# A change to a kernel

A Trainium2 kernel in raw Bass. Each change is traced through the code before it is run; then its result is given, and at the end why.

## The inputs

The reference program's inputs, by name, type and shape:

~~~text
x: float32 [16, 112, 256]
ctx_1024: float32 [16, 375, 256]
mask_1x1xSxS2_ik0: int32 [1, 1, 112, 375]
L0_attn_Wq: float32 [256, 256]
L0_attn_bq: float32 [256]
L0_attn_Wk: float32 [256, 256]
L0_attn_bk: float32 [256]
L0_attn_Wv: float32 [256, 256]
L0_attn_bv: float32 [256]
L0_attn_Wo: float32 [256, 256]
L0_attn_bo: float32 [256]
L0_attn_W_cross: float32 [16, 16, 16]
L0_attn_shift_weights: float32 [16, 8]
L0_attn_gate: float32 [16]
L0_xattn_w_q: float32 [256, 256]
L0_xattn_w_k: float32 [256, 256]
L0_xattn_w_v: float32 [256, 256]
L0_xattn_w_o: float32 [256, 256]
L0_ffn_w_gate: float32 [704, 256]
L0_ffn_w_up: float32 [704, 256]
L0_ffn_w_down: float32 [256, 704]
~~~

## The kernel

This version passes the check below. Parts that the changes do not touch are left out, as marked.

~~~python
from contextlib import ExitStack
import concourse.bass as bass
from concourse import mybir
F32 = mybir.dt.float32
# ... lines 5 to 11 stand in the diff
P = 128
B, S, D = 16, 112, 256
SC = 375
H, HD = 16, 16
PAIRS = H // 2
BIG = 2
GROUPS, GH = 4, 4
KC = 3
CK = P
KEYS = [min(CK, SC - c * CK) for c in range(KC)]
SCP = KC * CK
DT = D // P
HALF = P // 2
VW = 32
MS = 8
I = 704
IH = I // 2
IC = 6
ILAST = I - (IC - 1) * P
GU = 2 * I // P
BLK = 16
# ... lines 33 to 39 stand in the diff
PROB_ORDER = ["X0.0", "X1.0", "X0.1", "X1.1", "X0.2", "X1.2", "A0", "A1", "X2.0", "X3.0", "A2", "A3",
              "X2.1", "X3.1", "X2.2", "X3.2"]
MISC_ORDER = ["hT0", "hT1", "q", "down", "A.mT", "k", "X.xT", "v", "gate0", "up0", "gate1", "up1", "A.out",
              "A.att", "K0", "A.o", "X.out", "V0", "X.att", "K1", "A.xT", "V1", "X.mT", "X.o", "A.q", "V2"]
STAGES = {"front": 2, "selfa": 1, "context": 1, "cross": 0, "crosspv": -1, "ctail": -1, "ffn": -2, "ftail": -3}
STAGE_OF = {label: stage for stage, labels in (
    ("front", "q k v"), ("context", "K0 K1 V0 V1 V2"), ("ctail", "X.out X.att X.o"),
    ("ffn", "X.xT gate0 up0 gate1 up1"), ("ftail", "hT0 hT1 down")) for label in labels.split()}
# ... lines 48 to 54 stand in the diff
    if label[0] == "A":
        return "selfa"
    return "crosspv" if label[1].isdigit() and "." in label else "cross"
class Batch:
    def __init__(self, k, c):
        self.k, self.c = k, c
    def times(self, per, plus=0):
        n = per * self.c + plus
        return n if self.k is None else self.k * (2 * per) + n
    def round(self, per, plus=0):
        n = per * (self.c // 2) + plus
        return n if self.k is None else self.k * per + n
# ... lines 67 to 76 left out
class Ring:
    def __init__(self, order, full, taken, prep=False):
        self.order, self.full, self.taken = order, full, taken
        self.first, n = {}, 0
        self.labels = {}
        for ph in PHASES:
            if isinstance(ph, str):
                labels = PREP.get(ph, []) if prep else []
            else:
                live = stages(Batch(None, ph))
                labels = [x for x in order if stage_of(x) in live]
# ... lines 88 to 97 left out
    def wait_free(self, eng, slot, label, after=()):
        bank, _ = self.at(slot, label)
        need = {}
        for x, more in [(label, 0)] + [(x, 1) for x in after]:
            p, before = self.at(slot, x)
            static = self.at(Batch(None, slot.c) if isinstance(slot, Batch) else slot, x)[1] + more
            if p not in need or static > need[p][0]:
                need[p] = (static, before + more)
        for p, (static, count) in need.items():
            if static > 0:
                eng.wait_ge(self.taken[p], count)
        return bank
    def wait_full(self, eng, slot, label):
        bank, before = self.at(slot, label)
        eng.wait_ge(self.full[bank], before + 1)
        return bank
    def wait_taken(self, eng, slot, label):
        bank, before = self.at(slot, label)
        eng.wait_ge(self.taken[bank], before + 1)
class Chain:
    def __init__(self, sem, per):
        self.sem, self.per, self.n = sem, per, 0
    def done(self, ins):
        ins.then_inc(self.sem, 1)
        self.n += 1
    def wait(self, eng, batch):
        eng.wait_ge(self.sem, batch.times(self.per, self.n))
    def end(self):
        assert self.n == self.per, (self.sem, self.n, self.per)
        self.n = 0
def decoder_layer(nc, x, xT, ctxT, mask, wq, wkT, wvT, woT, bq, bk, bv, bo, wc, shift, gate,
                  xwqT, xwkT, xwvT, xwoT, wgu, wd, out):
    with ExitStack() as ctx:
        def sb(name, shape, dt=F32):
            return ctx.enter_context(nc.sbuf_tensor(name, shape, dt))
        def sem(name):
            return ctx.enter_context(nc.semaphore(name))
        ident = sb("ident", [P, P])
# ... lines 136 to 142 stand in the diff
        shift_a = sb("shift_a", [P, P], BF16)
        move_x = sb("move_x", [P, H, S], BF16)
        move_a = sb("move_a", [P, H, S], BF16)
# ... lines 146 to 151 left out
        woT_s = sb("woT_s", [P, DT, D])
        xwqT_s = sb("xwqT_s", [P, DT, D])
        xwkT_s = sb("xwkT_s", [P, DT, D])
        xwvT_s = sb("xwvT_s", [P, DT, D])
        xwoT_s = sb("xwoT_s", [P, DT, D])
# ... lines 157 to 163 stand in the diff
        gate_s = sb("gate_s", [P, DT])
        row_i = sb("row_i", [P, 1], I32)
        rowf_i = sb("rowf_i", [P, 2], I32)
# ... lines 167 to 179 left out
        wdT = sb("wdT", [P, IC, D])
        xT_s = sb("xT_s", [P, 2, DT, S])
# ... lines 182 to 190 stand in the diff
        xq_parts = sb("xq_parts", [P, 2, 2, DT, P], F16)
        xk_parts = sb("xk_parts", [P, 2, 2, DT, SCP], F16)
# ... lines 193 to 196 left out
        aV = sb("aV", [S, 2, H, VW])
# ... lines 198 to 200 left out
        junk = sb("junk", [S, 2, SC], BF16)
# ... lines 202 to 209 left out
        res = sb("res", [S, 3, D])
        stats = sb("stats", [S, 3, 6])
# ... lines 212 to 219 stand in the diff
        xqT = sb("xqT", [P, DT, S])
        th = sb("th", [S, 2, IH])
        gat = sb("gat", [S, 2, IH])
        hb = sb("hb", [S, I])
        hq = sb("hq", [S, I])
        hqT = sb("hqT", [P, IC, S])
# ... lines 226 to 236 stand in the diff
        aq_dram, ak_dram = scratch("aq_dram", P), scratch("ak_dram", P)
        xq_dram, xk_dram = scratch("xq_dram", P), scratch("xk_dram", SCP)
# ... lines 239 to 243 left out
        misc = [bank("misc0"), bank("misc1")]
        def pair(name):
            return [sem(f"{name}0"), sem(f"{name}1")]
# ... lines 247 to 253 stand in the diff
        y_out = pair("y_out")
        consts = sem("consts")
        rows = sem("rows")
        gate_exp = sem("gate_exp")
# ... lines 258 to 279 stand in the diff
            for i in range(-2, B + 3):
                slot(Batch(None, i))
                after(i)
        def wait_if(eng, s, value):
            if not (isinstance(value, int) and value <= 0):
                eng.wait_ge(s, value)
        @block.sync
        def _(sp):
            def prep():
                for t in range(DT):
                    heads = slice(t * (P // HD), (t + 1) * (P // HD))
                    sp.dma_start(shift_s[:, t, :], shift[heads, :].unsqueeze(1).to_broadcast([P // HD, HD, MS])).then_inc(w_mix, 16)
                    sp.dma_start(gate_s[:, t:t + 1], gate[heads, :].unsqueeze(1).to_broadcast([P // HD, HD, 1])).then_inc(w_mix, 16)
                sp.dma_start(wc_s[:], wc.rearrange("(t p) g -> p t g", p=P)).then_inc(w_mix, 16)
                sp.dma_start(wq_n[:], wq.rearrange("(t p) d -> p t d", p=P)).then_inc(w_mix, 16)
                sp.dma_start(bq_n[:], bq).then_inc(w_mix, 16)
                load_xT(Batch(None, 0))
# ... lines 297 to 303 stand in the diff
                load_x(Batch(None, 0))
                sp.dma_start(wgu_n[:], wgu.rearrange("(t p) d -> p t d", p=P)).then_inc(w_gu, 16)
            def after(i):
                if i != -2:
# ... lines 308 to 314 stand in the diff
            def load_xT(b):
                sp.dma_start(xT_s[:, b.par], xT.rearrange("(t p) s -> p t s", p=P)[:, :, bass.ds(b.times(S), S)]).then_inc(xT_in[b.par], 16)
            def load_x(b):
                sp.dma_start(x_s[:, b.par], x[bass.ds(b.times(S), S), :]).then_inc(x_in[b.par], 16)
            def load_ctx(b):
                sp.dma_start(ctxT_s[:, b.par], ctxT.rearrange("(t p) s -> p t s", p=P)[:, :, bass.ds(b.times(SC), SC)]).then_inc(ctx_in[b.par], 16)
            def put(b, parts, dram, out_sem, in_sem, key):
                wait_if(sp, in_sem[b.par], b.round(16))
                sp.nop(nofuse=True)
                for a in range(2):
                    src = parts[HALF * a:HALF * a + HALF, b.par].rearrange("p r t s -> p r (t s)")
# ... lines 326 to 336 left out
            def slot(i):
                live = stages(i)
# ... lines 339 to 343 left out
                if i.k is not None or 1 <= (i + 2).c < B:
# ... lines 345 to 348 left out
                    if i.k is not None or i.c >= 0:
                        miscs.wait_full(sp, i + -1, "V2")
                        sp.nop(nofuse=True)
# ... lines 352 to 361 stand in the diff
                    get(b, aq_dram, aQ, aq_out, aq_in, apv_done)
                if "ftail" in live:
                    b = live["ftail"]
                    sp.wait_ge(x_ready[2], b.times(1, 1))
                    sp.nop(nofuse=True)
                    sp.dma_start(out[bass.ds(b.times(S), S), :], y[:, b.par]).then_inc(y_out[b.par], 16)
                if "context" in live:
                    sp.wait_ge(xk_lo, live["context"].times(2, 2))
                    sp.nop(nofuse=True)
# ... lines 371 to 377 stand in the diff
            run(sp, prep, after, slot)
            for s in y_out:
# ... lines 380 to 383 left out
        def _(pool):
            def prep():
# ... lines 386 to 405 left out
                for tile in (move_x, move_a):
                    pool.affine_select(out=tile[:], in_=tile[:], compare_op=ALU.not_equal, fill=1.0, base=-H,
                                       pattern=[[0, H], [-1, S]], channel_multiplier=1).then_inc(consts, 1)
                pool.wait_ge(consts, 19)
                pool.memset(shift_a[0:H], 1.0).then_inc(consts, 1)
                pool.memset(half[:], -0.5).then_inc(consts, 1)
# ... lines 412 to 426 stand in the diff
                n, dst, done = (1, move_x, xdiag_ready) if cross else (0, move_a, adiag_ready)
                heads = slice(GH * g, GH * g + GH)
                pool.tensor_tensor(dst[0:H, heads, :], mT[:, n].unsqueeze(1).to_broadcast([H, GH, S]),
                                   negeye[:, heads].unsqueeze(2).to_broadcast([H, GH, S]), ALU.mult).then_inc(done, 1)
# ... lines 431 to 449 stand in the diff
                if ct:
                    power(1, ct)
# ... lines 452 to 458 stand in the diff
                return act.activation(dst, src, ACT.Identity, **kw)
            def prep():
                act.wait_ge(w_mix, 16 * 7)
                act.activation(sige[:], gate_s[:], ACT.Exp, scale=-1.0).then_inc(gate_exp, 1)
                m = miscs.wait_full(act, "prep", "wq")
# ... lines 464 to 469 stand in the diff
                    m = miscs.wait_full(act, f"after{i}", label)
                    if label[0] == "g":
                        n = min(2, GU - 2 * f) * P
                        copy(wguT[:, :, 2 * f * P:2 * f * P + n],
                             misc[m][:].rearrange("p (t o) -> p t o", t=DT)[:, :, 0:n]).then_inc(miscs.taken[m], 1)
# ... lines 475 to 481 left out
            def exp_self(i, b, g):
                m = probs.wait_full(act, i, f"A{g}")
                wait_if(act, apv_done, b.times(GROUPS, g - 1))
                act.activation(aP[:, g % 2], prob[m][0:S, 0:GH * S].rearrange("p (h q) -> p h q", h=GH),
                               ACT.Exp).then_inc(probs.taken[m], 1)
            def exp_cross(i, b, g, c):
                if c == 0:
                    wait_if(act, xpv_done, b.times(GROUPS, g - 1))
                m = probs.wait_full(act, i, f"X{g}.{c}")
# ... lines 491 to 503 stand in the diff
                copy(kcf[:, t], misc[m][:, 0:SC]).then_inc(miscs.taken[m], 1)
                miscs.wait_taken(act, i, f"K{t}")
                if t == 0:
                    wait_if(act, xk_out, b.times(64, -64))
                copy(xk_parts[:, b.par, 0, t, 0:SC], kcf[:, t]).then_inc(xk_hi, 1)
            def ctxv(i, b, c):
                m = miscs.wait_full(act, i, f"V{c}")
                wait_if(act, xpv_done, b.times(GROUPS, -GROUPS))
# ... lines 512 to 522 stand in the diff
            def pv_out(b, pv, pv_done, dst, ready):
                act.wait_ge(pv_done, b.times(GROUPS, GROUPS))
                copy(dst[:, b.par], pv[:, 0:GROUPS * S].rearrange("p (g q) -> p g q", g=GROUPS)).then_inc(ready, 1)
            def take(i, label, dst, n=DT):
                m = miscs.wait_full(act, i, label)
                copy(dst, misc[m][:, 0:n * S].rearrange("p (t s) -> p t s", t=n)).then_inc(miscs.taken[m], 1)
# ... lines 529 to 535 left out
            def slot(i):
                live = stages(i)
                fr, a, kv, c, p, ct, f, ft = (live.get(n) for n in STAGES)
# ... lines 539 to 552 left out
                if fr:
                    k_hi(i, fr)
                if p:
                    exp_cross(i, p, 0, 2)
# ... lines 557 to 562 stand in the diff
                if f:
                    tanh(i, f, 0)
# ... lines 565 to 586 left out
                if ct:
                    take(i, "X.att", xattT[:])
# ... lines 589 to 594 stand in the diff
                if c:
                    maxima(i, 1, "X.mT")
# ... lines 597 to 599 left out
                    ctxv(i, kv, 2)
            run(act, prep, turned_weights, slot)
# ... lines 602 to 629 stand in the diff
                last(dve.tensor_tensor(dst.rearrange("p (n k) -> p n k", k=BLK), t1.rearrange("p (n k) -> p n k", k=BLK),
                                       qscale[0:n, 0:nb].unsqueeze(2).to_broadcast([n, nb, BLK]), ALU.mult))
            count = [0]
            def step(ins):
                count[0] += 1
                ins.then_inc(prep_c, 1)
                dve.wait_ge(prep_c, count[0])
            def prep():
# ... lines 638 to 652 left out
                for t in range(DT):
# ... lines 654 to 656 left out
                    dve.tensor_tensor(blockdiag[:, t].rearrange("p a g n -> p a n g"),
                                      mix[:, t].unsqueeze(1).unsqueeze(1).to_broadcast([P, 2, GH, HD]),
                                      headsel[:].rearrange("p (a n) -> p a n", a=2).unsqueeze(3).to_broadcast([P, 2, GH, HD]),
                                      ALU.mult).then_inc(diag_ready, 1)
                m = miscs.wait_full(dve, "prep", "bq")
                dve.tensor_copy(bq_s[:], misc[m][:, 0:DT]).then_inc(miscs.taken[m], 1)
                miscs.wait_taken(dve, "prep", "bq")
                dve.wait_ge(w_qk, 16 * 5)
                dve.wait_ge(consts, 23)
# ... lines 666 to 671 stand in the diff
            def masks():
                dve.wait_ge(w_mask, 32)
                step(dve.tensor_scalar(maskbias[:], mask_i, 0, NEG, ALU.is_equal, ALU.mult))
                step(dve.memset(shift_x[:], 0.0))
# ... lines 676 to 683 stand in the diff
                    v, nb = wgu_n[:, 2 * f:2 * f + n].rearrange("p t d -> p (t d)"), n * D // BLK
                else:
                    v, nb = wd_n[:, f - 6], I // BLK
                if part is scale_blocks:
                    dve.wait_ge(w_gu if f < 6 else w_dn, 16)
# ... lines 689 to 694 left out
            def max_self(i, b, g):
                m = scores.wait_full(dve, i, f"A{g}")
                dve.tensor_reduce(amax[:, b.par, GH * g:GH * g + GH],
                                  score[m][0:S, 0:GH * S].rearrange("p (h k) -> p h k", h=GH),
                                  AX.X, ALU.max).then_inc(scores.taken[m], 1)
            def max_cross(i, b, pair):
                for h in HEAD_PAIRS[pair]:
                    m = scores.wait_full(dve, i, f"X{h}")
# ... lines 703 to 739 stand in the diff
                c_norm[n].done(dve.reciprocal(rsum[:, n], v[:, :, HD]))
                c_norm[n].wait(dve, b)
                dve.tensor_tensor(att[:, n], v[:, :, 0:HD], rsum[:, n].unsqueeze(2).to_broadcast([S, H, HD]),
                                  ALU.mult).then_inc(miscs.taken[m], 1)
                c_norm[n].end()
            def add_residual(i, n, label, add):
                m = miscs.wait_full(dve, i, label)
                dve.tensor_tensor(res[:, n], misc[m][0:S, 0:D], add, ALU.add).then_inc(miscs.taken[m], 1)
# ... lines 748 to 756 left out
            def layernorm(b, n, dst):
                dve.wait_ge(rstd_ready[n], b.times(1, 1))
                dve.tensor_scalar(dst, res[:, n], mv[:, n, 0:1], rstd[:, n], ALU.subtract,
                                  ALU.mult).then_inc(x_ready[n], 1)
            def quant_x(b, part):
                c = c_quant[0]
                if part is scale_blocks:
                    dve.wait_ge(x_ready[1], b.times(1, 1))
                part(x2[:, b.par], xq[:], 1.0, S, D // BLK, c.done, lambda: c.wait(dve, b),
                     lambda ins: ins.then_inc(xq_ready, 1))
                if part is round_blocks:
                    c.end()
# ... lines 769 to 785 left out
            def slot(i):
                live = stages(i)
                fr, a, kv, c, p, ct, f, ft = (live.get(n) for n in STAGES)
# ... lines 789 to 791 left out
                if f:
                    layernorm(f, 1, x2[:, f.par])
                    quant_x(f, scale_blocks)
# ... lines 795 to 822 stand in the diff
                if c:
# ... lines 824 to 841 left out
                    max_cross(i, c, 6)
# ... lines 843 to 848 stand in the diff
                if a:
# ... lines 850 to 858 stand in the diff
                if kv:
                    ctxk_lo(i, kv, 0)
                if f:
                    quant_h(f, 1, divide_blocks)
                if kv:
# ... lines 864 to 870 stand in the diff
                    moments(i, ct, 1, "X.o")
# ... lines 872 to 876 left out
        def _(pe):
            def prep():
# ... lines 879 to 881 left out
                for dt in range(DT):
                    for t in range(DT):
                        mm = pe.matmul(misc[m][:, dt * D + t * P:dt * D + (t + 1) * P], wq_n[:, t, dt * P:(dt + 1) * P],
# ... lines 885 to 887 left out
                for t in range(DT):
                    mm = pe.matmul(misc[m][:, t:t + 1], blockdiag[:, t].rearrange("p a g n -> p (a g n)"), bq_n[:, t:t + 1],
                                   start=True, stop=True)
                mm.then_inc(miscs.full[m], 1)
                miscs.wait_taken(pe, "prep", "wq")
                pe.wait_ge(w_qk, 16 * 5)
            def turn_weights(i):
# ... lines 895 to 900 stand in the diff
                    if label[0] == "g":
                        pe.wait_ge(wfq, f + 1)
                        for t in range(DT):
                            for n in range(min(2, GU - 2 * f)):
                                mm = pe.transpose(misc[m][:, t * D + n * P:t * D + (n + 1) * P],
# ... lines 906 to 909 left out
                    for c in range(2):
                        k = P if 2 * f + c < IC - 1 else ILAST
                        for t in range(DT):
                            mm = pe.transpose(misc[m][0:k, c * D + t * P:c * D + (t + 1) * P],
# ... lines 914 to 917 left out
            def scores_self(i, b, big):
# ... lines 919 to 925 left out
                for n in range(GH):
                    for a in range(2):
                        rows_ = slice(HALF * a, HALF * a + HALF)
                        mm = pe.matmul(score[m[a]][:, n * S:(n + 1) * S], aQ[rows_, b.par, DT * n + big, :],
# ... lines 930 to 987 left out
            def project(i, label, weightT, actT, n, after=()):
                m = miscs.wait_free(pe, i, label, after)
                for t in range(DT):
                    for c in range(DT):
                        mm = pe.matmul(misc[m][:, t * n:(t + 1) * n], weightT[:, c, t * P:(t + 1) * P], actT[:, c, :],
                                       start=(c == 0), stop=(c == DT - 1))
                mm.then_inc(miscs.full[m], 1)
            def project_rows(i, label, actT, weightT, rows_, cols, after=()):
                m = miscs.wait_free(pe, i, label, after)
                for c in range(DT):
                    mm = pe.matmul(misc[m][0:rows_, 0:cols], actT(c), weightT(c), start=(c == 0), stop=(c == DT - 1))
# ... lines 999 to 1007 left out
            def ctx_k(i, b, t):
# ... lines 1009 to 1011 left out
                for c in range(DT):
                    mm = pe.matmul(misc[m][:, 0:SC], xwkT_s[:, c, t * P:(t + 1) * P], ctxT_s[:, b.par, c, :],
                                   start=(c == 0), stop=(c == DT - 1))
                mm.then_inc(miscs.full[m], 1)
            def ctx_v(i, b, n):
                lo, k = n * CK, KEYS[n]
                project_rows(i, f"V{n}", lambda c: ctxT_s[:, b.par, c, lo:lo + k], lambda c: xwvT_s[:, c], k, D)
            def turn_out(i, b, label, src, ready):
                m = miscs.wait_free(pe, i, label)
                pe.wait_ge(ready, b.times(1, 1))
                for g in range(GROUPS):
                    mm = pe.transpose(misc[m][0:S, g * P:(g + 1) * P], src[:, b.par, g, :], ident[:])
                mm.then_inc(miscs.full[m], 1)
            def turn(i, label, src, chunks, free, after=()):
                m = miscs.wait_free(pe, i, label, after)
                for n, c in enumerate(chunks):
# ... lines 1028 to 1040 stand in the diff
            def down(i, b):
                m = miscs.wait_free(pe, i, "down", after=("hT0", "hT1"))
                for c in range(IC):
                    k = P if c < IC - 1 else ILAST
                    mm = pe.matmul(misc[m][0:S, 0:D], hqT[0:k, c, :], wdT[0:k, c, :], start=(c == 0), stop=(c == IC - 1))
                mm.then_inc(miscs.full[m], 1)
            def slot(i):
                live = stages(i)
                fr, a, kv, c, p, ct, f, ft = (live.get(n) for n in STAGES)
# ... lines 1050 to 1122 left out
                    scores_cross(i, c, 5)
                if a:
# ... lines 1125 to 1131 stand in the diff
                if c:
                    scores_cross(i, c, 6)
# ... lines 1134 to 1141 left out
                if ct:
                    turn(i, "X.att", att[:, 1].rearrange("p h d -> p (h d)"), range(DT), D, after=("X.out",))
# ... lines 1144 to 1150 stand in the diff
                    turn_max(i, c, "X.mT", xmax)
                if ct:
                    project_rows(i, "X.o", lambda c: xattT[:, c], lambda c: xwoT_s[:, c], S, D, after=("X.att",))
# ... lines 1154 to 1160 left out
def kernel(**inputs):
# ... lines 1162 to 1165 left out
    order = np.arange(D).reshape(2 * DT, GH, HD).transpose(0, 2, 1).reshape(D)
    laid = {
        "x": a["x"].reshape(B * S, D),
        "xT": a["x"].reshape(B * S, D).T,
# ... lines 1170 to 1176 stand in the diff
        "xwoT": a["L0_xattn_w_o"].T,
        "wgu": np.concatenate([a["L0_ffn_w_gate"], a["L0_ffn_w_up"]], axis=0), "wd": a["L0_ffn_w_down"],
# ... lines 1179 to 1189 left out
~~~

## The check

Each version is built for the chip and then run in the instruction-level simulator with its race detector on. The run must end, and the outputs must be finite and agree with the reference within bounds. A version can fail by a data race, a semaphore race, a deadlock, NaN or inf, wrong values, a read of memory that it has not written, or a refusal by the build. The simulator fills memory that was never written with NaN and refuses most reads of bytes that still belong to an earlier tile.

## Change 1, to the kernel above

~~~diff
--- before.py
+++ after.py
@@ -5,7 +5,7 @@
 BF16 = mybir.dt.bfloat16
 F16 = mybir.dt.float16
 I32 = mybir.dt.int32
-U32 = mybir.dt.uint32
+U16 = mybir.dt.uint16
 ALU = mybir.AluOpType
 ACT = mybir.ActivationFunctionType
 AX = mybir.AxisListType
@@ -33,7 +33,7 @@
 NEG = -1.0e30
 EPS = 1e-5
 SCALE = float(HD) ** -0.5
-TIE = 1.0 + 2.0 ** -22
+TIE = 1.0 - 2.0 ** -22
 ROUND = 0.75 * 2.0 ** 23
 HEAD_PAIRS = [(8 * g + n, 8 * g + 4 + n) for g in range(BIG) for n in range(GH)]
 SCORE_ORDER = ["A0", "A1", "A2", "A3"] + [f"X{h}" for heads in HEAD_PAIRS for h in heads]
@@ -48,7 +48,7 @@
 QUANT_AFTER = {-2: [0, 1]}
 QUANT_WITHIN = {-1: [2, 3], 0: [4, 5], 1: [6, 7]}
 TURN_AFTER = {-1: ["gu0", "gu1", "gu2"], 0: ["gu3", "gu4"], 1: ["gu5"], 2: ["dn0", "dn1", "dn2"]}
-PREP = {"prep": ["wq", "bq"], **{f"after{i}": labels for i, labels in TURN_AFTER.items()}}
+PREP = {"prep": ["wq", "bq"], "after-2": ["bo"], **{f"after{i}": labels for i, labels in TURN_AFTER.items()}}
 def stage_of(label):
     if label in STAGE_OF:
         return STAGE_OF[label]
@@ -136,7 +136,6 @@
         identb = sb("identb", [S, P], BF16)
         negeye = sb("negeye", [H, H], F32)
         alive = sb("alive", [S, 1])
-        alive_eye = sb("alive_eye", [S, S])
         causal4 = sb("causal4", [S, GH, S], BF16)
         maskbias = sb("maskbias", [S, SC], BF16)
         shift_x = sb("shift_x", [P, SCP], BF16)
@@ -157,7 +156,7 @@
         bq_n = sb("bq_n", [P, DT])
         bq_s = sb("bq_s", [P, DT])
         bk_s = sb("bk_s", [P, DT])
-        bv_s = sb("bv_s", [S, D])
+        bv_s = sb("bv_s", [P, DT])
         bo_s = sb("bo_s", [S, D])
         wc_s = sb("wc_s", [P, DT, HD])
         shift_s = sb("shift_s", [P, DT, MS])
@@ -182,9 +181,6 @@
         x_s = sb("x_s", [S, 2, D])
         xres = sb("xres", [S, 2, D])
         ctxT_s = sb("ctxT_s", [P, 2, DT, SC])
-        qf = sb("qf", [P, 2, DT, S])
-        kf = sb("kf", [P, DT, S])
-        qcf = sb("qcf", [P, DT, S])
         kcf = sb("kcf", [P, DT, SC])
         aq_parts = sb("aq_parts", [P, 2, 2, DT, P], F16)
         ak_parts = sb("ak_parts", [P, 2, 2, DT, P], F16)
@@ -212,8 +208,10 @@
         mv = sb("mv", [S, 3, 2])
         veps = sb("veps", [S, 3, 1])
         rstd = sb("rstd", [S, 3, 1])
+        lnscale = sb("lnscale", [S, 1])
+        lnshift = sb("lnshift", [S, 3, 1])
         x1 = sb("x1", [S, 2, D])
-        x1kept = sb("x1kept", [S, 2, D])
+        x1kept = sb("x1kept", [S, 3, D])
         x1T = sb("x1T", [P, DT, S])
         x2 = sb("x2", [S, 2, D])
         xq = sb("xq", [S, D])
@@ -226,11 +224,10 @@
         y = sb("y", [S, 2, D])
         NB = max(2 * D, I) // BLK
         qt1 = sb("qt1", [P, NB * BLK])
-        qt2 = sb("qt2", [P, NB * BLK])
-        mask_i, mask_t_i = qt1[0:S, 0:SC].bitcast(I32), qt2[:, 0:SC].bitcast(I32)
+        qt2 = sb("qt2", [P, NB * BLK], BF16)
+        mask_i, mask_t_i = qt1[0:S, 0:SC].bitcast(I32), sb("mask_t", [P, SC], I32)[:]
         qamax = sb("qamax", [P, NB])
         qscale = sb("qscale", [P, NB])
-        qties = sb("qties", [P, NB])
         qinv = sb("qinv", [P, NB])
         def scratch(name, width):
             return nc.dram_tensor(name, (2, 2, 4, HD, GH, DT, width), F16, kind="Internal").ap()
@@ -247,7 +244,8 @@
         scores = Ring(SCORE_ORDER, pair("score_full"), pair("score_taken"))
         probs = Ring(PROB_ORDER, pair("prob_full"), pair("prob_taken"))
         miscs = Ring(MISC_ORDER, pair("misc_full"), pair("misc_taken"), prep=True)
-        w_mix, w_qk, w_x, w_gu, w_dn, w_mask = (sem(n) for n in ("w_mix", "w_qk", "w_x", "w_gu", "w_dn", "w_mask"))
+        w_mix, w_qk, w_x, w_wo, w_gu, w_dn, w_mask = (sem(n) for n in ("w_mix", "w_qk", "w_x", "w_wo", "w_gu", "w_dn",
+                                                                     "w_mask"))
         xT_in, x_in, ctx_in = pair("xT_in"), pair("x_in"), pair("ctx_in")
         aq_out, ak_out, xq_out, xk_out = sem("aq_out"), sem("ak_out"), sem("xq_out"), sem("xk_out")
         aq_in, ak_in, xq_in, xk_in = pair("aq_in"), pair("ak_in"), pair("xq_in"), pair("xk_in")
@@ -258,22 +256,25 @@
         prep_c = sem("prep_c")
         diag_ready = sem("diag_ready")
         mask_ready = sem("mask_ready")
+        bo_ready = sem("bo_ready")
         wfq = sem("wfq")
         xres_ready, kept = sem("xres_ready"), sem("kept")
         aq_hi, aq_lo, ak_hi, ak_lo = (sem(n) for n in ("aq_hi", "aq_lo", "ak_hi", "ak_lo"))
-        xq_hi, xq_lo, xk_hi, xk_lo = (sem(n) for n in ("xq_hi", "xq_lo", "xk_hi", "xk_lo"))
+        xq_hi, xk_hi, xk_lo = (sem(n) for n in ("xq_hi", "xk_hi", "xk_lo"))
         adiag_ready, xdiag_ready = sem("adiag_ready"), sem("xdiag_ready")
         aexp, xexp = sem("aexp"), sem("xexp")
         apv_done, xpv_done = sem("apv_done"), sem("xpv_done")
         aoT_ready, xoT_ready = sem("aoT_ready"), sem("xoT_ready")
         var_ready = [sem(f"var_ready{n}") for n in range(3)]
         rstd_ready = [sem(f"rstd_ready{n}") for n in range(3)]
+        scale_ready = sem("scale_ready")
+        shift_ready = [sem(f"shift_ready{n}") for n in range(3)]
         x_ready = [sem(f"x_ready{n}") for n in range(3)]
         xq_ready, hq_ready = sem("xq_ready"), sem("hq_ready")
         tanh_ready = sem("tanh_ready")
         c_norm = [Chain(sem("c_norm0"), 1), Chain(sem("c_norm1"), 1)]
         c_ln = [Chain(sem(f"c_ln{n}"), 2) for n in range(3)]
-        c_quant = [Chain(sem("c_quantx"), 9), Chain(sem("c_quanth0"), 9), Chain(sem("c_quanth1"), 9)]
+        c_quant = [Chain(sem("c_quantx"), 8), Chain(sem("c_quanth0"), 8), Chain(sem("c_quanth1"), 8)]
         block = ctx.enter_context(nc.Block())
         def run(eng, prep, after, slot):
             prep()
@@ -297,7 +298,7 @@
                 sp.dma_start(wkT_s[:], wkT.rearrange("(t p) d -> p t d", p=P)).then_inc(w_qk, 16)
                 sp.dma_start(bk_s[:], bk).then_inc(w_qk, 16)
                 sp.dma_start(wvT_s[:], wvT.rearrange("(t p) d -> p t d", p=P)).then_inc(w_qk, 16)
-                sp.dma_start(bv_s[:], bv.partition_broadcast(S)).then_inc(w_qk, 16)
+                sp.dma_start(bv_s[:], bv).then_inc(w_qk, 16)
                 sp.dma_start(bo_s[:], bo.partition_broadcast(S)).then_inc(w_qk, 16)
                 sp.dma_start(mask_i, mask).then_inc(w_mask, 16)
                 sp.dma_start(mask_t_i[H:P, :], mask).then_inc(w_mask, 16)
@@ -308,7 +309,8 @@
                     return
                 load_xT(Batch(None, 1))
                 load_ctx(Batch(None, 0))
-                for dst, src in ((woT_s, woT), (xwqT_s, xwqT), (xwkT_s, xwkT), (xwvT_s, xwvT)):
+                sp.dma_start(woT_s[:], woT.rearrange("(t p) d -> p t d", p=P)).then_inc(w_wo, 16)
+                for dst, src in ((xwqT_s, xwqT), (xwkT_s, xwkT), (xwvT_s, xwvT)):
                     sp.dma_start(dst[:], src.rearrange("(t p) d -> p t d", p=P)).then_inc(w_x, 16)
                 sp.dma_start(wd_n[:], wd.rearrange("(t p) d -> p t d", p=P)).then_inc(w_dn, 16)
                 sp.dma_start(xwoT_s[:], xwoT.rearrange("(t p) d -> p t d", p=P)).then_inc(w_x, 16)
@@ -352,10 +354,14 @@
                     load_ctx(b)
                 if "front" in live:
                     b = live["front"]
-                    sp.wait_ge(ak_lo, b.times(1, 1))
+                    sp.wait_ge(ak_lo, b.times(DT - 1, DT - 1))
+                    sp.nop(nofuse=True)
+                    miscs.wait_taken(sp, i, "k")
                     sp.nop(nofuse=True)
                     put(b, ak_parts, ak_dram, ak_out, ak_in, True)
-                    sp.wait_ge(aq_lo, b.times(1, 1))
+                    sp.wait_ge(aq_lo, b.times(DT - 1, DT - 1))
+                    sp.nop(nofuse=True)
+                    miscs.wait_taken(sp, i, "q")
                     sp.nop(nofuse=True)
                     put(b, aq_parts, aq_dram, aq_out, aq_in, False)
                     get(b, ak_dram, aK, ak_out, ak_in, apv_done)
@@ -371,7 +377,7 @@
                     put(live["context"], xk_parts, xk_dram, xk_out, xk_in, True)
                     get(live["context"], xk_dram, xK, xk_out, xk_in, xpv_done)
                 if "selfa" in live:
-                    sp.wait_ge(xq_lo, live["selfa"].times(1, 1))
+                    miscs.wait_taken(sp, i, "A.q")
                     sp.nop(nofuse=True)
                     put(live["selfa"], xq_parts, xq_dram, xq_out, xq_in, False)
                     get(live["selfa"], xq_dram, xQ, xq_out, xq_in, xpv_done)
@@ -412,15 +418,19 @@
                 pool.memset(aV[:], 1.0).then_inc(consts, 1)
                 pool.memset(xV[:], 1.0).then_inc(consts, 1)
                 pool.wait_ge(w_qk, 16 * 5)
+            def after(i):
+                if i == -2:
+                    pool.wait_ge(mask_ready, 1)
+                    miscs.wait_taken(pool, "after-2", "bo")
             def residual(b):
                 pool.wait_ge(x_in[b.par], b.round(16, 16))
                 wait_if(pool, x_ready[0], b.times(1, -1))
+                pool.nop(nofuse=True)
                 pool.tensor_tensor(xres[:, b.par], x_s[:, b.par], bo_s[:], ALU.add).then_inc(xres_ready, 1)
             def keep_x1(b):
-                pool.wait_ge(x_ready[0], b.times(1, 1))
-                wait_if(pool, x_ready[1], b.times(1, -1))
-                pool.nop(nofuse=True)
-                pool.tensor_copy(x1kept[:, b.par], x1[:, b.par]).then_inc(kept, 1)
+                wait_if(pool, x_ready[1], b.times(1, -2))
+                pool.tensor_scalar(x1kept[:, b.c % 3], res[:, 0], mv[:, 0, 0:1], rstd[:, 0], ALU.subtract,
+                                   ALU.mult).then_inc(kept, 1)
             def diagonal(i, b, g, cross):
                 if g == 0:
                     miscs.wait_taken(pool, i, "X.mT" if cross else "A.mT")
@@ -431,19 +441,33 @@
             def power(n, b):
                 pool.wait_ge(var_ready[n], b.times(1, 1))
                 pool.tensor_tensor(rstd[:, n], veps[:, n], half[:], ALU.pow).then_inc(rstd_ready[n], 1)
+            def shifts(n, b):
+                pool.wait_ge(rstd_ready[n], b.times(1, 1))
+                scale = rstd[:, n]
+                if n == 0:
+                    wait_if(pool, x_ready[0], b.times(1, 0))
+                    pool.nop(nofuse=True)
+                    pool.tensor_tensor(lnscale[:], rstd[:, 0], alive[:], ALU.mult).then_inc(scale_ready, 1)
+                    pool.wait_ge(scale_ready, b.times(1, 1))
+                    scale = lnscale[:]
+                elif n == 2:
+                    wait_if(pool, x_ready[2], b.times(1, 0))
+                    pool.nop(nofuse=True)
+                pool.tensor_scalar(lnshift[:, n], mv[:, n, 0:1], scale, -1.0, ALU.mult, ALU.mult).then_inc(shift_ready[n], 1)
             def slot(i):
                 live = stages(i)
                 fr, a, kv, c, p, ct, f, ft = (live.get(n) for n in STAGES)
-                if c:
-                    keep_x1(c)
                 if a:
                     residual(a)
                     for g in range(GROUPS):
                         diagonal(i, a, g, False)
                 if ft:
                     power(2, ft)
+                    shifts(2, ft)
                 if a:
                     power(0, a)
+                    shifts(0, a)
+                    keep_x1(a)
                 if c:
                     diagonal(i, c, 0, True)
                     diagonal(i, c, 1, True)
@@ -452,7 +476,7 @@
                 if c:
                     diagonal(i, c, 2, True)
                     diagonal(i, c, 3, True)
-            run(pool, prep, lambda i: None, slot)
+            run(pool, prep, after, slot)
         @block.scalar
         def _(act):
             def copy(dst, src, **kw):
@@ -464,6 +488,7 @@
                 copy(wqT_s[:], misc[m][:].rearrange("p (t o) -> p t o", t=DT)).then_inc(miscs.taken[m], 1)
                 act.wait_ge(w_qk, 16 * 5)
                 act.wait_ge(consts, 23)
+                miscs.wait_taken(act, "prep", "bq")
             def turned_weights(i):
                 for label in TURN_AFTER.get(i, ()):
                     f = int(label[2:])
@@ -491,13 +516,19 @@
                 act.activation(xP[0:KEYS[c], g % 2, c], prob[m][0:KEYS[c], 0:GH * S].rearrange("p (h q) -> p h q", h=GH),
                                ACT.Exp).then_inc(probs.taken[m], 1)
             def q_hi(i, b):
-                miscs.wait_taken(act, i, "q")
+                m = miscs.wait_full(act, i, "q")
                 wait_if(act, aq_out, b.times(64, -64))
-                copy(aq_parts[:, b.par, 0, :, 0:S], qf[:, b.par]).then_inc(aq_hi, 1)
+                for t in range(DT):
+                    copy(aq_parts[:, b.par, 0, t, 0:S], misc[m][:, t * S:(t + 1) * S], bias=bq_s[:, t:t + 1]).then_inc(aq_hi, 1)
             def k_hi(i, b):
-                miscs.wait_taken(act, i, "k")
+                m = miscs.wait_full(act, i, "k")
                 wait_if(act, ak_out, b.times(64, -64))
-                copy(ak_parts[:, b.par, 0, :, 0:S], kf[:]).then_inc(ak_hi, 1)
+                for t in range(DT):
+                    copy(ak_parts[:, b.par, 0, t, 0:S], misc[m][:, t * S:(t + 1) * S], bias=bk_s[:, t:t + 1]).then_inc(ak_hi, 1)
+            def v_self(i, b):
+                m = miscs.wait_full(act, i, "v")
+                wait_if(act, apv_done, b.times(GROUPS, -GROUPS))
+                copy(aV[:, b.par, :, 0:HD], misc[m][0:S, 0:D].rearrange("p (h d) -> p h d", h=H)).then_inc(miscs.taken[m], 1)
             def ctxk_hi(i, b, t):
                 m = miscs.wait_full(act, i, f"K{t}")
                 wait_if(act, xk_lo, b.times(2, t - 1))
@@ -512,11 +543,12 @@
                 copy(xV[0:KEYS[c], b.par, c, :, 0:HD], misc[m][0:KEYS[c], 0:D].rearrange("p (h d) -> p h d", h=H)).then_inc(miscs.taken[m], 1)
             def xq_hi_(i, b):
                 m = miscs.wait_full(act, i, "A.q")
-                wait_if(act, xq_lo, b.times(1, 0))
-                copy(qcf[:], misc[m][:, 0:DT * S].rearrange("p (t s) -> p t s", t=DT), scale=SCALE).then_inc(miscs.taken[m], 1)
-                miscs.wait_taken(act, i, "A.q")
                 wait_if(act, xq_out, b.times(64, -64))
-                copy(xq_parts[:, b.par, 0, :, 0:S], qcf[:]).then_inc(xq_hi, 1)
+                copy(xq_parts[:, b.par, 0, :, 0:S], misc[m][:, 0:DT * S].rearrange("p (t s) -> p t s", t=DT),
+                     scale=SCALE).then_inc(xq_hi, 1)
+            def layernorm(b, n, dst):
+                act.wait_ge(shift_ready[n], b.times(1, 1))
+                copy(dst, res[:, n], scale=lnscale[:] if n == 0 else rstd[:, n], bias=lnshift[:, n]).then_inc(x_ready[n], 1)
             def maxima(i, n, label):
                 m = miscs.wait_full(act, i, label)
                 copy(mT[:, n], misc[m][0:H, 0:S]).then_inc(miscs.taken[m], 1)
@@ -557,6 +589,12 @@
                     exp_cross(i, p, 1, 2)
                 if f:
                     take(i, "X.xT", xqT[:])
+                if ft:
+                    wait_if(act, y_out[ft.par], ft.round(16))
+                    act.nop(nofuse=True)
+                    layernorm(ft, 2, y[:, ft.par])
+                if fr:
+                    v_self(i, fr)
                 if a:
                     exp_self(i, a, 0)
                     exp_self(i, a, 1)
@@ -589,6 +627,7 @@
                 if kv:
                     ctxk_hi(i, kv, 1)
                 if a:
+                    layernorm(a, 0, x1[:, a.par])
                     take(i, "A.xT", x1T[:])
                 if kv:
                     ctxv(i, kv, 1)
@@ -602,28 +641,27 @@
         @block.vector
         def _(dve):
             def scale_blocks(v, dst, factor, n, nb, done, wait, last):
-                a, s, t, r = (z[0:n, 0:nb] for z in (qamax, qscale, qties, qinv))
+                a, s, r = (z[0:n, 0:nb] for z in (qamax, qscale, qinv))
                 done(dve.tensor_reduce(a, v.rearrange("p (n k) -> p n k", k=BLK), AX.X, ALU.max,
                                        apply_absolute_value=True))
                 wait()
                 done(dve.tensor_scalar(s, a, factor / 6.0, 1e-12, ALU.mult, ALU.max))
                 wait()
-                done(dve.tensor_scalar(t, s, TIE / factor, None, ALU.mult))
-                wait()
-                done(dve.reciprocal(r, t))
+                done(dve.reciprocal(r, s))
             def divide_blocks(v, dst, factor, n, nb, done, wait, last):
                 t1, t2 = qt1[0:n, 0:nb * BLK], qt2[0:n, 0:nb * BLK]
                 wait()
                 done(dve.tensor_tensor(t1.rearrange("p (n k) -> p n k", k=BLK), v.rearrange("p (n k) -> p n k", k=BLK),
                                        qinv[0:n, 0:nb].unsqueeze(2).to_broadcast([n, nb, BLK]), ALU.mult))
                 wait()
-                done(dve.tensor_scalar(t2.bitcast(U32), t1.bitcast(U32), 0x7F800000, None, ALU.bitwise_and))
+                done(dve.tensor_scalar(t2.bitcast(U16), t1.bitcast(U16).rearrange("p (n k) -> p n k", k=2)[:, :, 1],
+                                       0x7F80, None, ALU.bitwise_and))
                 wait()
-                done(dve.tensor_scalar(t2, t2, 1.0, ROUND, ALU.max, ALU.mult))
+                done(dve.tensor_scalar(t2, t2, 1.0 / factor, ROUND * factor, ALU.max, ALU.mult))
             def round_blocks(v, dst, factor, n, nb, done, wait, last):
                 t1, t2 = qt1[0:n, 0:nb * BLK], qt2[0:n, 0:nb * BLK]
                 wait()
-                done(dve.tensor_tensor(t1, t1, t2, ALU.add))
+                done(dve.scalar_tensor_tensor(out=t1, in0=t1, scalar=TIE * factor, in1=t2, op0=ALU.mult, op1=ALU.add))
                 wait()
                 done(dve.tensor_tensor(t1, t1, t2, ALU.subtract))
                 wait()
@@ -666,6 +704,8 @@
             def after(i):
                 if i == -2:
                     masks()
+                    m = miscs.wait_full(dve, "after-2", "bo")
+                    dve.tensor_tensor(bo_s[:], bo_s[:], misc[m][0:S, 0:D], ALU.add).then_inc(miscs.taken[m], 1)
                 for f in QUANT_AFTER.get(i, ()):
                     for part in (scale_blocks, divide_blocks, round_blocks):
                         quant_part(f, part)
@@ -676,8 +716,7 @@
                 step(dve.tensor_scalar(shift_x[:, 0:SC], mask_t_i, 0, NEG, ALU.is_equal, ALU.mult))
                 step(dve.memset(shift_x[0:H], 1.0))
                 step(dve.tensor_scalar(junk[:, 0], mask_i, 0, None, ALU.not_equal))
-                step(dve.tensor_reduce(alive[:], junk[:, 0], AX.X, ALU.max))
-                dve.tensor_scalar(alive_eye[:], ident[0:S, 0:S], alive[:, 0:1], None, ALU.mult).then_inc(mask_ready, 1)
+                dve.tensor_reduce(alive[:], junk[:, 0], AX.X, ALU.max).then_inc(mask_ready, 1)
             def quant_part(f, part):
                 if f < 6:
                     n = min(2, GU - 2 * f)
@@ -703,37 +742,33 @@
                     dve.nop(nofuse=True)
                     dve.tensor_tensor_reduce(junk[:, m], score[m][0:S, 0:SC], maskbias[:], 1.0, -3.0e38, ALU.add, ALU.max,
                                              xmax[:, b.par, h:h + 1]).then_inc(scores.taken[m], 1)
-            def q_lo(i, b, first):
-                if first:
-                    m = miscs.wait_full(dve, i, "q")
-                    dve.tensor_tensor(qf[:, b.par], misc[m][:, 0:DT * S].rearrange("p (t s) -> p t s", t=DT),
-                                      bq_s[:].unsqueeze(2).to_broadcast([P, DT, S]), ALU.add).then_inc(miscs.taken[m], 1)
-                    return
-                dve.wait_ge(aq_hi, b.times(1, 1))
-                dve.tensor_tensor(aq_parts[:, b.par, 1, :, 0:S], qf[:, b.par], aq_parts[:, b.par, 0, :, 0:S],
-                                  ALU.subtract).then_inc(aq_lo, 1)
-            def k_lo(i, b, first):
-                if first:
-                    m = miscs.wait_full(dve, i, "k")
-                    dve.tensor_tensor(kf[:], misc[m][:, 0:DT * S].rearrange("p (t s) -> p t s", t=DT),
-                                      bk_s[:].unsqueeze(2).to_broadcast([P, DT, S]), ALU.add).then_inc(miscs.taken[m], 1)
-                    return
-                dve.wait_ge(ak_hi, b.times(1, 1))
-                dve.tensor_tensor(ak_parts[:, b.par, 1, :, 0:S], kf[:], ak_parts[:, b.par, 0, :, 0:S],
-                                  ALU.subtract).then_inc(ak_lo, 1)
-            def v_self(i, b):
-                m = miscs.wait_full(dve, i, "v")
-                wait_if(dve, apv_done, b.times(GROUPS, -GROUPS))
-                dve.tensor_tensor(aV[:, b.par, :, 0:HD], misc[m][0:S, 0:D].rearrange("p (h d) -> p h d", h=H),
-                                  bv_s[:].rearrange("p (h d) -> p h d", h=H), ALU.add).then_inc(miscs.taken[m], 1)
+            def q_lo(i, b):
+                m = miscs.wait_full(dve, i, "q")
+                dve.wait_ge(aq_hi, b.times(DT, DT))
+                for t in range(DT):
+                    lo = dve.scalar_tensor_tensor(out=aq_parts[:, b.par, 1, t, 0:S], in0=misc[m][:, t * S:(t + 1) * S],
+                                                  scalar=bq_s[:, t:t + 1], in1=aq_parts[:, b.par, 0, t, 0:S], op0=ALU.add,
+                                                  op1=ALU.subtract)
+                    lo.then_inc(*((aq_lo, 1) if t < DT - 1 else (miscs.taken[m], 1)))
+            def k_lo(i, b):
+                m = miscs.wait_full(dve, i, "k")
+                dve.wait_ge(ak_hi, b.times(DT, DT))
+                for t in range(DT):
+                    lo = dve.scalar_tensor_tensor(out=ak_parts[:, b.par, 1, t, 0:S], in0=misc[m][:, t * S:(t + 1) * S],
+                                                  scalar=bk_s[:, t:t + 1], in1=ak_parts[:, b.par, 0, t, 0:S], op0=ALU.add,
+                                                  op1=ALU.subtract)
+                    lo.then_inc(*((ak_lo, 1) if t < DT - 1 else (miscs.taken[m], 1)))
             def ctxk_lo(i, b, t):
                 dve.wait_ge(xk_hi, b.times(2, t + 1))
                 dve.tensor_tensor(xk_parts[:, b.par, 1, t, 0:SC], kcf[:, t], xk_parts[:, b.par, 0, t, 0:SC],
                                   ALU.subtract).then_inc(xk_lo, 1)
             def xq_lo_(i, b):
+                m = miscs.wait_full(dve, i, "A.q")
                 dve.wait_ge(xq_hi, b.times(1, 1))
-                dve.tensor_tensor(xq_parts[:, b.par, 1, :, 0:S], qcf[:], xq_parts[:, b.par, 0, :, 0:S],
-                                  ALU.subtract).then_inc(xq_lo, 1)
+                dve.scalar_tensor_tensor(out=xq_parts[:, b.par, 1, :, 0:S],
+                                         in0=misc[m][:, 0:DT * S].rearrange("p (t s) -> p t s", t=DT), scalar=SCALE,
+                                         in1=xq_parts[:, b.par, 0, :, 0:S], op0=ALU.mult,
+                                         op1=ALU.subtract).then_inc(miscs.taken[m], 1)
             def normalise(i, b, n, label):
                 m = miscs.wait_full(dve, i, label)
                 v = misc[m][0:S].rearrange("p (h d) -> p h d", h=H)
@@ -795,28 +830,25 @@
                 if a:
                     max_self(i, a, 2)
                     max_self(i, a, 3)
+                if f:
+                    quant_x(f, divide_blocks)
                 if fr:
-                    q_lo(i, fr, True)
-                if f:
-                    quant_x(f, divide_blocks)
+                    q_lo(i, fr)
+                if f:
                     quant_x(f, round_blocks)
                 if ft:
+                    wait_if(dve, x_ready[2], ft.times(1, 0))
+                    dve.nop(nofuse=True)
                     add_residual(i, 2, "down", x2[:, ft.par])
                     moments(i, ft, 2, "down")
                 if fr:
-                    k_lo(i, fr, True)
-                    q_lo(i, fr, False)
-                    k_lo(i, fr, False)
-                    v_self(i, fr)
+                    k_lo(i, fr)
                 quant_within(i, 0)
                 quant_within(i, 1)
                 quant_within(i, 2)
                 if c:
                     max_cross(i, c, 0)
                     max_cross(i, c, 1)
-                if ft:
-                    wait_if(dve, y_out[ft.par], ft.round(16))
-                    layernorm(ft, 2, y[:, ft.par])
                 if f:
                     gate_(i, f, 0)
                     up(i, f, 0)
@@ -843,6 +875,10 @@
                 quant_within(i, 3)
                 if a:
                     dve.wait_ge(xres_ready, a.times(1, 1))
+                    wait_if(dve, x_ready[0], a.times(1, 0))
+                    dve.nop(nofuse=True)
+                    wait_if(dve, kept, a.times(1, 0))
+                    dve.nop(nofuse=True)
                     add_residual(i, 0, "A.o", xres[:, a.par])
                 if ct:
                     normalise(i, ct, 1, "X.out")
@@ -850,9 +886,6 @@
                     moments(i, a, 0, "A.o")
                 if c:
                     max_cross(i, c, 7)
-                if a:
-                    wait_if(dve, kept, a.times(1, -1))
-                    layernorm(a, 0, x1[:, a.par])
                 quant_within(i, 4)
                 if f:
                     quant_h(f, 1, scale_blocks)
@@ -864,7 +897,7 @@
                     ctxk_lo(i, kv, 1)
                 if ct:
                     dve.wait_ge(kept, ct.times(1, 1))
-                    add_residual(i, 1, "X.o", x1kept[:, ct.par])
+                    add_residual(i, 1, "X.o", x1kept[:, ct.c % 3])
                 if f:
                     quant_h(f, 1, round_blocks)
                 if ct:
@@ -895,6 +928,12 @@
                 if i == -2:
                     pe.wait_ge(consts, 23)
                     pe.wait_ge(mask_ready, 1)
+                    pe.wait_ge(w_wo, 16)
+                    m = miscs.wait_free(pe, "after-2", "bo")
+                    for c in range(DT):
+                        mm = pe.matmul(misc[m][0:S, 0:D], bv_s[:, c:c + 1].to_broadcast([P, S]), woT_s[:, c],
+                                       start=(c == 0), stop=(c == DT - 1))
+                    mm.then_inc(miscs.full[m], 1)
                 for label in TURN_AFTER.get(i, ()):
                     f = int(label[2:])
                     m = miscs.wait_free(pe, f"after{i}", label)
@@ -1028,13 +1067,9 @@
                     k = min(P, free - c * P)
                     mm = pe.transpose(misc[m][0:k, n * S:(n + 1) * S], src[:, c * P:c * P + k], ident[0:S, 0:S])
                 mm.then_inc(miscs.full[m], 1)
-            def turn_alive(i, b):
+            def turn_x1(i, b):
                 pe.wait_ge(x_ready[0], b.times(1, 1))
-                m = miscs.wait_free(pe, i, "A.xT")
-                for t in range(DT):
-                    mm = pe.matmul(misc[m][:, t * S:(t + 1) * S], x1[:, b.par, t * P:(t + 1) * P], alive_eye[:],
-                                   start=True, stop=True)
-                mm.then_inc(miscs.full[m], 1)
+                turn(i, "A.xT", x1[:, b.par], range(DT), D)
             def gate_up(i, b, what, u):
                 lo = (I if what == "up" else 0) + u * IH
                 project_rows(i, f"{what}{u}", lambda c: xqT[:, c], lambda c: wguT[:, c, lo:lo + IH], S, IH)
@@ -1125,7 +1160,7 @@
                     turn(i, "A.att", att[:, 0].rearrange("p h d -> p (h d)"), range(DT), D, after=("A.out",))
                 if kv:
                     if i.k is None and kv.c == 0:
-                        pe.wait_ge(w_x, 16 * 5)
+                        pe.wait_ge(w_x, 16 * 4)
                     ctx_k(i, kv, 0)
                 if p:
                     pv_cross(i, p, 1, 2)
@@ -1144,7 +1179,7 @@
                 if kv:
                     ctx_k(i, kv, 1)
                 if a:
-                    turn_alive(i, a)
+                    turn_x1(i, a)
                 if kv:
                     ctx_v(i, kv, 1)
                 if c:
@@ -1170,7 +1205,7 @@
         "ctxT": a["ctx_1024"].reshape(B * SC, D).T,
         "mask": a["mask_1x1xSxS2_ik0"].reshape(S, SC),
         "wq": a["L0_attn_Wq"], "wkT": a["L0_attn_Wk"][order].T, "wvT": a["L0_attn_Wv"].T, "woT": a["L0_attn_Wo"].T,
-        "bq": a["L0_attn_bq"].reshape(DT, P).T, "bk": a["L0_attn_bk"][order].reshape(DT, P).T, "bv": a["L0_attn_bv"], "bo": a["L0_attn_bo"],
+        "bq": a["L0_attn_bq"].reshape(DT, P).T, "bk": a["L0_attn_bk"][order].reshape(DT, P).T, "bv": a["L0_attn_bv"].reshape(DT, P).T, "bo": a["L0_attn_bo"],
         "wc": a["L0_attn_W_cross"].reshape(H * HD, HD), "shift": a["L0_attn_shift_weights"],
         "gate": a["L0_attn_gate"].reshape(H, 1),
         "xwqT": a["L0_xattn_w_q"][order].T, "xwkT": a["L0_xattn_w_k"][order].T, "xwvT": a["L0_xattn_w_v"].T,
~~~

### Trace

1. Hunks in order.
- Imports and constants: U32→U16, TIE, PREP["after-2"]=["bo"].
- Buffers: alive_eye, qf, kf, qcf, qties go. bv_s becomes [P,DT], x1kept three slots, qt2 BF16, with new mask_t, lnscale and lnshift.
- Semaphores: w_wo, bo_ready, scale_ready and shift_ready are new; xq_lo goes; c_quant 9→8.
- sync: w_wo is split from w_x; the wait for A.q becomes `wait_taken`, and k and q get a `wait_taken` beside their lo waits.
- Pool: after(-2), keep_x1 moved to `a`, new shifts().
- ACT: q_hi, k_hi and xq_hi_ read PSUM, plus v_self and layernorm for n=0 and 2.
- DVE: quantiser arithmetic, bo_s update, fused lo parts, residual waits.
- PE: bo matmul, turn_x1, w_x count. Host: bv layout.

2. Space. Removed per partition: 448+1016+1792+896+896+1408+176 = 6632 bytes. Added: 1024 (x1kept), 1500 (mask_t), about 16. The total shrinks.

3. DMA counts. w_x now gets xwqT, xwkT, xwvT and xwoT: 4×16, and PE waits `16 * 4`. woT has w_wo, waited at 16 before the bo matmul, and PE keeps this order later. w_qk still has five DMAs.

4. bo. `bv_s[:, c:c+1].to_broadcast([P, S])` against `woT_s[:, c]` gives bv·Wo on all S rows. bv is laid as (t p) and woT as "(t p) d", so rows agree. Softmax rows are divided by their own sum, so the V bias passes whole and moves into bo. DVE adds misc[0:S,0:D] and increments taken; Pool waits `miscs.wait_taken(pool, "after-2", "bo")` before its first residual at slot -1. PHASES is left out, so whether it holds "after-2" is unseen.

5. Is a Batch index `b.c % 3` wrong in a device loop? run calls `slot(Batch(None, i))` for every i from -2 to 18, so c is the batch number. keep_x1 writes batch i+1 at slot i while ctail reads i-1. The slot reused is that of i-2; the wait is x_ready[1] ≥ (i+1)-2 = i-1, meaning layernorms 0..i-2 are done. DVE does batch i-2 at the start of slot i, so there is neither overwrite nor cycle. For a=0 and 1 the wait is skipped, for a=2 its value is 0; a=15 waits 13, all reachable.

6. q path. ACT waits q full, writes two hi parts (aq_hi +2 per batch). DVE waits b.times(2,2): 2, 4, ... 32. It then reads the same bank, so ACT and DVE never overlap in it. aq_lo gets 1 per batch and sync waits times(1,1); the second part increments taken, which sync also waits for. Re-use of aq_parts: batch b waits 64(b-1) on aq_out, batches to b-2, the same parity. k is the same. bq_s is written by DVE; ACT waits taken "bq" in prep. bk_s is covered by w_qk. Each scalar_tensor_tensor has one PSUM tensor and one SBUF tensor, within the Trainium skill's PSUM rule of one PSUM tensor input for VectorE.

7. A.q. hi = f16(SCALE·p), lo = SCALE·p − hi, written after xq_hi; sync waits taken, which only DVE now increments. The next user of that bank waits the same count. The DVE call's place is left out.

8. v on ACT. aV batch b waits apv_done ≥ 4b−4, batches 0..b−2, same parity; at slot i that is batch i, finished in the earlier slot. ACT had waited consts 23, so the memset of ones precedes. No wait on the current slot's self attention arises.

9. Layernorm 0. Chain: var_ready[0] → power → rstd_ready → lnscale (scale_ready waited on the same Pool) → lnshift → shift_ready → ACT. The self-waits on rstd_ready and scale_ready order each Pool write before Pool's own read of it. For x1 reuse, ACT had already waited A.xT full of the batch two back.

10. Layernorm 2. rstd[:,2] is now read by ACT. power(2) rewrites it with no direct x_ready wait; is that a race? It waits var_ready[2] of the new batch, which follows DVE's `wait_if(dve, x_ready[2], ft.times(1, 0))`. That orders it. y waits y_out.round(16), batch c−2.

11. Can ACT block in layernorm(ft,2)? It needs Pool power(2), which sits behind diagonal(a,·), which needs A.mT taken by ACT. exp_self(a,0) follows directly and needs those diagonals, so maxima for A.mT must come earlier in ACT's slot. DVE reaches moments(ft,2) after q_lo, which needs aq_hi. On the misc ring q, down, A.mT, k, X.xT, v: A.mT needs q taken, k needs down taken, v needs k taken; DVE does q_lo, down, k_lo in that order. No cycle in the printed lines.

12. Layernorm(a,0) on ACT sits before A.xT and after K1, as in MISC_ORDER. DVE's moments(a,0) comes before max_cross(c,7), so X.mT later on ACT does not hold it. Pool's shifts(0) follows power(0) directly.

13. Quantiser counts: scale 3, divide 3, round 2 = 8, matching Chain 8. Arithmetic: t1 = v/s; the high uint16 of each word (`[:, :, 1]`, little-endian) masked by 0x7F80 is the bf16 power of two. max(·,1/factor)·ROUND·factor is 1.5·2^k, exact in bf16 for a power-of-two factor; the factor for h is left out. Tie case 2.5: 2.5·(1−2^-22)=2.4999994, plus 1.5·2^23 with ulp 1 rounds to 2, the downward choice the old TIE also made. Exactly 2.0 keeps exponent 2, step 1, and gives 2. 6.0 at exponent 4, step 2, gives 6. Small values use step 0.5. In the scale part, s has floor 1e-12, so 1/s is finite.

14. mask_t. DVE reads `mask_t_i` on all 128 partitions, while the DMA writes only H:P, and w_mask 32 is two DMAs. Who writes 0:H? The old qt2 view had the same printed writes; a Pool memset may stand in the lines left out, under either name. If it used qt2, the new buffer's 16 rows are unwritten. The result in rows 0:H is overwritten by `memset(shift_x[0:H], 1.0)`, and an int32 compare yields finite values, so values are safe; a refused read remains possible.

15. turn_x1: transposes [S,P] chunks with ident[0:S,0:S] after x_ready[0]; turn itself waits for the bank. The result has the same layout as before. PE needs nothing from alive directly.

16. Weighing: the counts, reuse waits and bank orders close. The riskiest new access is ACT's read of res[:,0] and lnscale across engines, closed by shift_ready[0] before the read and by the x_ready[0] waits behind it: DVE's before add_residual, Pool's in shifts(). Remaining doubt lies in mask_t rows 0:H, PHASES and the h factor. The forecast is a pass.

Verdict before the run: it passes the check (chance of passing: 77 in 100).

### Result

The version passed the check.

## Why change 1 passed

A near version failed with a data race:

~~~text
RaceCondition: Single-core race (core 0)
READ(bq_s) without proper synchronization with prior op WRITE(bq_s) which is DVE instruction #20, but this READ is only synchronized with DVE instructions through #19.
Prior Instruction I-3418 : DVE TensorCopy wait:S[misc_full1]>=1 out=[dt.float32@bq_s_set:[[2, 128], [1, 2]]] in=[dt.float32@misc1_set:[[512, 128], [1, 2]]]  update:S[misc_taken1]++1
Current Instruction I-1702 : ACT Activation wait:S[misc_full0]>=2 out=[dt.float16@aq_parts_set:[[1024, 128], [1, 112]]] in=[dt.float32@misc0_set:[[512, 128], [1, 112]], dt.float32@bq_s_set:[[2, 128], [1, 1]], 1, 0] func=ActivationFunctionType.Identity  update:S[aq_hi]++1
~~~

From that version to this one (the hunks that bear on the fault; 5 others are left out):

~~~diff
--- before.py
+++ after.py
@@ -489,4 +489,5 @@
                 act.wait_ge(w_qk, 16 * 5)
                 act.wait_ge(consts, 23)
+                miscs.wait_taken(act, "prep", "bq")
             def turned_weights(i):
                 for label in TURN_AFTER.get(i, ()):
~~~

The change makes ACT a new reader of `bq_s`: `q_hi` passes `bias=bq_s[:, t:t + 1]`. DVE writes those bytes in prep with `dve.tensor_copy(bq_s[:], misc[m][:, 0:DT])`, which increments `misc_taken1`.

ACT's other printed prep waits are on DMA (`w_mix`, `w_qk`), on `consts` and on the `wq` bank. `q_hi` waits for PE's fill of `q`, and that fill does not wait for DVE's copy. The line that orders the read is `miscs.wait_taken(act, "prep", "bq")`: the count it waits for is the increment carried by the copy itself.

The near version lacks that line. Its message names exactly this pair: I-3418, the DVE TensorCopy with `update:S[misc_taken1]++1`, and I-1702, the ACT Activation that waits only `S[misc_full0]>=2`. ACT was ordered through DVE instruction #19, and the copy is #20.

Before the change the only printed reader of `bq_s` was DVE, in `q_lo`. It was protected by `miscs.wait_taken(dve, "prep", "bq")`.

The rule comes from the message and the code: a read on another engine must be ordered after the writing instruction's completion, here by a wait for the increment that the copy itself carries.

The trace in hindsight. The forecast was right. Step 6 decided it: "ACT waits taken "bq" in prep" is the line whose absence made the near version race. Step 16 ranked `res[:,0]` and `lnscale` as riskiest instead, so the real point was closed but not weighted.

Two details are inexact and change nothing. Step 5 counts the wait as skipped for a=0 and 1 only, but `wait_if` also skips a value of 0, so a=2 is skipped too. Step 11 says exp_self(a,0) follows layernorm(ft,2) directly, but `v_self(i, fr)` stands between them; it needs k taken, which DVE's `k_lo` gives. The other steps hold as far as the printed lines show. Recounted: 6632 bytes removed, four DMAs of 16 in `w_x`, `aq_hi` ending at 32, quantiser 3+3+2 = 8.

Steps 4, 7, 11, 13 and 14 lean partly on left-out lines: PHASES, call places, the h factor and rows 0:H of `mask_t`. The pass settles these for the simulator: the bo entry works, no cycle stops the run, values agree, and no refused read occurs. How a chip runs it is not run.

To carry over. When a change moves the use of a prepared constant to another engine, find which engine writes that constant and check that the new reader is ordered after that write, by a wait for its own increment or for something that is itself ordered after it; waits on DMAs or on a matmul fill of another bank that were not ordered after the write do not cover it.
